# A change to a kernel

A Trainium2 kernel in Tile for eight cores. Each change is traced through the code before it is run; then its result is given, and at the end why.

## The inputs

From the reference program:

~~~python
kernel_name = 'mk_conv_preact_d1_conv_nchw512_483e7f'
_drawn_inputs = setup_float32
def setup_float32(seed: int = 0):
    np.random.seed(seed)
    _w = jnp.asarray
    def _rec_inputs():
        import jax
        import jax.numpy as jnp
        _gk = jax.random.key(0)
        x = -0.0006322 + 1.001 * jax.random.normal(jax.random.fold_in(_gk, 1), (2, 512, 53, 53), jnp.float32)
        return x
    x = _rec_inputs()
    def _L0_conv_setup():
        import jax, jax.numpy as jnp
        import numpy as np
        B, C, H, W = (2, 512, 53, 53)
        N_HEADS = 8
        D_HEAD = C // N_HEADS
        key = jax.random.key(0)
        k1, k2, k3, k4 = jax.random.split(key, 4)
        scale = D_HEAD ** (-0.5)
        return {'x': jax.random.normal(k1, (B, C, H, W), dtype=jnp.float32), 'w_in': jax.random.normal(k2, (3 * C, C), dtype=jnp.float32) * 0.02, 'pos_h': jax.random.normal(k3, (H, D_HEAD), dtype=jnp.float32) * scale, 'pos_w': jax.random.normal(k4, (W, D_HEAD), dtype=jnp.float32) * scale}
    _L0_conv_all = _L0_conv_setup()
    _L0_conv_in = {k: v for k, v in _L0_conv_all.items() if k in ('w_in', 'pos_h', 'pos_w', )}
    del _L0_conv_all
    return {
        "x": x,
        "L0_conv_w_in": _L0_conv_in["w_in"],
        "L0_conv_pos_h": _L0_conv_in["pos_h"],
        "L0_conv_pos_w": _L0_conv_in["pos_w"],
    }
def setup_float32(seed=0):
    import zlib
    import numpy as np
    out = dict(_drawn_inputs(seed))
    spreads = {}
    factors = {'L0_conv_pos_h': 8.0, 'L0_conv_pos_w': 8.0}
    for name, (base, spread) in spreads.items():
        noise = np.random.default_rng([zlib.crc32(name.encode()), seed]).standard_normal(out[name].shape)
        drawn = base * np.exp(spread * noise) if base else spread * noise
        out[name] = jnp.asarray(drawn.astype(out[name].dtype))
    for name, factor in factors.items():
        out[name] = (out[name] * factor).astype(out[name].dtype)
    return out
def setup_inputs():
    return {k: jnp.asarray(v).astype(jnp.bfloat16) for k, v in setup_float32(0).items()}
~~~

## The kernel

This version passes the check below.

~~~python
import concourse.bass as bass
from concourse import mybir
FP32 = mybir.dt.float32
BF16 = mybir.dt.bfloat16
ALU = mybir.AluOpType
ACTF = mybir.ActivationFunctionType
ET = mybir.EngineType
HW = 2809
HWP = 2816
NJ = 22
IB = [(0, 512), (512, 512), (1024, 512), (1536, 512), (2048, 505), (2553, 256)]
CH = [(0, 512), (512, 512), (1024, 512), (1536, 512), (2048, 512), (2560, 256)]
SHIFT = 44.0
DV = 1864
WARM = 6
def input_shard_spec():
    return {"x": ("core_a", None, None, None)}
def kernel(tc, ins, outs):
    nc = tc.nc
    x, w_in, pos_h, pos_w = ins["x"], ins["L0_conv_w_in"], ins["L0_conv_pos_h"], ins["L0_conv_pos_w"]
    out = outs[0]
    pid = nc.partition_id()
    xv = x[:, :, :, :].rearrange("b (t p) h w -> p (b t) (h w)", p=128)
    outv = out[:, :, :, :].rearrange("b (t p) h w -> p (b t) (h w)", p=128)
    hp = pid % 4
    with (
        tc.tile_pool(name="const", bufs=1) as cp,
        tc.tile_pool(name="big", bufs=1) as big,
        tc.tile_pool(name="ptile", bufs=31) as pp,
        tc.tile_pool(name="psum_s", bufs=12) as sp,
        tc.tile_pool(name="fin", bufs=1) as fin,
        tc.tile_pool(name="pss", bufs=2, space=bass.MemoryType.PSUM) as pss,
        tc.tile_pool(name="psb", bufs=1, space=bass.MemoryType.PSUM) as psb,
    ):
        evs = [big.tile([128, 8, n], BF16, name=f"ev{k}") for k, (_, n) in enumerate(IB)]
        r2 = cp.tile([128, 8, 2], FP32, name="r2")
        xt = big.tile([128, 4, HWP], BF16, name="xt")
        xo = big.tile([128, HW], BF16, name="xo")
        wrs = [pp.tile([128, 2, 512], BF16, name="P") for _ in range(2)]
        wr = [wrs[0][:, 0, :], wrs[0][:, 1, :], wrs[1][:, 0, :]]
        ph = cp.tile([53, 2, 64], BF16, name="ph")
        pw = cp.tile([53, 2, 64], BF16, name="pw")
        ident = cp.tile([128, 128], BF16, name="ident")
        gB = cp.tile([128, 128], FP32, name="gB")
        epst = cp.tile([128, 1], FP32, name="epst")
        vaug = big.tile([128, NJ, 2, 64], BF16, name="vaug")
        ones = cp.tile([128, 2, 64], BF16, name="ones")
        wT = big.tile([128, 4, 384], BF16, name="wT")
        wS = big.tile([128, 4, 384], BF16, name="wS")
        embT = big.tile([128, HWP], FP32, name="embT")
        phT = cp.tile([128, 53], FP32, name="phT")
        pwT = cp.tile([128, 53], FP32, name="pwT")
        qT = big.tile([128, HWP], BF16, name="qT")
        kT = big.tile([128, HWP], BF16, name="kT")
        bqv = cp.tile([128, 2], FP32, name="bqv")
        scr = pp.tile([128, 2, 512], BF16, name="P")[:].rearrange("p a b -> p (a b)")
        def B(i, shape, dt, name):
            return psb.tile(shape, dt, name=name, tag=f"b{i}")
        with tc.collective(replica_groups=[list(range(8))], shared_outs=[e[:] for e in evs] + [r2[:]], sems=7) as cc, \
                tc.manual_schedule(engines={ET.PE, ET.DVE, ET.Activation, ET.Pool}):
            nc.scalar.preload_act_table_set("natural_log_exp_and_others")
            nc.scalar.dma_start(out=ph[:], in_=pos_h[:, :].unsqueeze(1).broadcast_to([53, 2, 64]))
            nc.scalar.dma_start(out=pw[:], in_=pos_w[:, :].unsqueeze(1).broadcast_to([53, 2, 64]))
            nc.sync.dma_start(out=xo[:, 0:DV], in_=xv[:, bass.ds(hp, 1), 0:DV])
            nc.sync.dma_start(out=xo[:, DV:HW], in_=xv[:, bass.ds(hp, 1), DV:HW])
            for g in (1, 0, 2):
                nc.sync.dma_start(out=wr[g], in_=w_in[bass.ds(hp * 128 + g * 512, 128), :])
            nc.sync.dma_start(out=xt[:, :, 0:512], in_=xv[:, :, 0:512])
            nc.vector.memset(ident[:], 1.0)
            nc.vector.memset(gB[:], DV / (16.0 * HW))
            nc.vector.memset(epst[:], 1e-5)
            nc.vector.memset(ones[:], 1.0)
            nc.vector.memset(embT[:, HW:HWP], 0.0)
            nc.gpsimd.affine_select(out=ident[:], in_=ident[:], compare_op=ALU.is_equal, fill=0.0, base=0,
                                    pattern=[[-1, 128]], channel_multiplier=1)
            gBv = gB[:].rearrange("p (a b) -> p a b", b=16)
            nc.gpsimd.affine_select(out=gBv, in_=gBv, compare_op=ALU.is_ge, fill=0.0, base=0,
                                    pattern=[[-16, 8], [0, 16]], channel_multiplier=1)
            nc.gpsimd.affine_select(out=gBv, in_=gBv, compare_op=ALU.is_ge, fill=0.0, base=15,
                                    pattern=[[16, 8], [0, 16]], channel_multiplier=-1)
            nc.gpsimd.affine_select(out=ones[:, 1, :], in_=ones[:, 1, :], compare_op=ALU.is_ge, fill=0.0,
                                    base=HW - 128 * (NJ - 1) - 1, pattern=[[0, 64]], channel_multiplier=-1)
            for i, (src, dst) in enumerate(((ph, phT), (pw, pwT))):
                pt2 = B(i, [128, 1024], BF16, "ptp")
                nc.tensor.transpose(pt2[:, 0:53], src[:].rearrange("p a b -> p (a b)"), ident[0:53, 0:53])
                nc.scalar.activation(dst[:], pt2[:, 0:53], ACTF.Copy, scale=0.125)
            def emb_rows(r0, rn):
                nc.gpsimd.tensor_tensor(
                    out=embT[:, r0 * 53:(r0 + rn) * 53].rearrange("p (a b) -> p a b", b=53),
                    in0=phT[:, r0:r0 + rn].unsqueeze(2).broadcast_to([128, rn, 53]),
                    in1=pwT[:].unsqueeze(1).broadcast_to([128, rn, 53]), op=ALU.add)
            emb_rows(0, 10)
            emb_rows(10, 22)
            bst = cp.tile([128, 4, 6], FP32, name="bst")
            mv = cp.tile([128, 2], FP32, name="mv")
            asum = cp.tile([128, 2], FP32, name="asum")
            gst = cp.tile([128, 2], FP32, name="gst")
            mr = cp.tile([128, 2], FP32, name="mr")
            nv = cp.tile([128, 1], FP32, name="nv")
            rm = cp.tile([128, 4, 2], FP32, name="rm")
            mb = cp.tile([128, 4], BF16, name="mb")
            q4 = DV // 4
            for ci in range(4):
                nc.vector.bn_stats(bst[:, ci, :], xo[:, ci * q4:(ci + 1) * q4])
            nc.scalar.activation(scr[:, 0:HW - DV], xo[:, DV:HW], ACTF.Identity, scale=1.0 / DV, accum_out=asum[:, 0:1])
            nc.scalar.activation(scr[:, 0:HW - DV], xo[:, DV:HW], ACTF.Square, scale=DV ** -0.5, accum_out=asum[:, 1:2])
            nc.vector.bn_aggr(mv[:], bst[:].rearrange("p a b -> p (a b)"))
            nc.vector.scalar_tensor_tensor(out=mv[:, 1:2], in0=mv[:, 0:1], scalar=mv[:, 0:1], in1=mv[:, 1:2],
                                           op0=ALU.mult, op1=ALU.add)
            wtp = []
            for g in (1, 0, 2):
                pt = B(g, [128, 2, 4, 128], BF16, "wtp")
                for t in range(4):
                    nc.tensor.transpose(pt[:, 0, t, :], wr[g][:, t * 128:(t + 1) * 128], ident[:])
                wtp.append((g, pt))
            gp = B(3, [128, 512], FP32, "gp")
            nc.tensor.matmul(gp[:, 0:2], lhsT=gB[:], rhs=mv[:], start=True, stop=False)
            nc.tensor.matmul(gp[:, 0:2], lhsT=gB[:], rhs=asum[:], start=False, stop=True)
            nc.vector.tensor_copy(gst[:], gp[:, 0:2])
            nc.vector.scalar_tensor_tensor(out=nv[:], in0=gst[:, 0:1], scalar=gst[:, 0:1], in1=gst[:, 1:2],
                                           op0=ALU.mult, op1=ALU.subtract)
            nc.scalar.activation(nv[:], nv[:], ACTF.Ln, scale=-1.0, bias=epst[:])
            nc.scalar.activation(mr[:, 1:2], nv[:], ACTF.Exp, scale=-0.5)
            nc.vector.tensor_copy(mr[:, 0:1], gst[:, 0:1])
            for c0, cn in ((512, 1024), (1536, HW - 1536)):
                nc.vector.tensor_copy(xt[:, 0, c0:c0 + 1], gst[:, 0:1])
                nc.sync.dma_start(out=xt[:, :, c0:c0 + cn], in_=xv[:, :, c0:c0 + cn])
            inc = cc.remote_dma_broadcast_einops(r2[:], mr[:], remote_sem=cc.sems[6], repeat="R p f -> S p R f")
            cc.wait_inc(cc.sems[6], inc, acquire=[r2[:]])
            for g, pt in wtp:
                nc.vector.tensor_copy(wT[:, :, g * 128:(g + 1) * 128], pt[:, 0, :, :])
            wu = pss.tile([128, 2, 512], FP32, name="S")
            for _ in range(WARM):
                nc.tensor.matmul(wu[:, 0, :], lhsT=ident[:], rhs=xt[:, 0, 0:512], start=True, stop=True)
            nc.gpsimd.tensor_copy(rm[:], r2[:, bass.ds((pid // 4) * 4, 4), :])
            emb_rows(32, 21)
            nc.gpsimd.memset(xt[:, :, HW:HWP], 0.0)
            for t in range(4):
                if t == 3:
                    nc.scalar.activation(wS[:, t, 0:256], wT[:, t, 0:256], ACTF.Copy, scale=rm[:, t, 1:2])
                else:
                    nc.vector.tensor_scalar(wS[:, t, 0:256], wT[:, t, 0:256], rm[:, t, 1:2], None, op0=ALU.mult)
            nc.vector.tensor_scalar(mb[:], rm[:, :, 0], -1.0, None, op0=ALU.mult)
            nc.scalar.activation(wS[:, 3, 256:384], wT[:, 3, 256:384], ACTF.Copy, scale=rm[:, 3, 1:2])
            def mm_q(qp, c0, cn):
                for t in range(4):
                    nc.tensor.matmul(qp, lhsT=wS[:, t, 0:128], rhs=xt[:, t, c0:c0 + cn], start=(t == 0), stop=(t == 3))
            def mm_k(kp, c0, cn):
                for t in range(4):
                    nc.tensor.matmul(kp, lhsT=wS[:, t, 128:256], rhs=xt[:, t, c0:c0 + cn], start=(t == 0), stop=(t == 3))
            def ev_k(kp, c0, cn):
                nc.vector.scalar_tensor_tensor(out=kT[:, c0:c0 + cn], in0=kp, scalar=8.0, in1=embT[:, c0:c0 + cn],
                                               op0=ALU.mult, op1=ALU.add)
            def bias(bp, col, w0):
                for t in range(4):
                    nc.tensor.matmul(bp[:, 0:1], lhsT=wS[:, t, w0:w0 + 128], rhs=mb[:, t:t + 1], start=(t == 0), stop=(t == 3))
                nc.vector.tensor_copy(bqv[:, col:col + 1], bp[:, 0:1])
            def halves(w0, c, b, evac):
                c0, cn = CH[c]
                p = [None]
                def half(t0):
                    if t0 == 0:
                        p[0] = B(b() if callable(b) else b, [128, 512], FP32, "pj")
                    for t in (t0, t0 + 1):
                        nc.tensor.matmul(p[0][:, 0:cn], lhsT=wS[:, t, w0:w0 + 128], rhs=xt[:, t, c0:c0 + cn],
                                         start=(t == 0), stop=(t == 3))
                    did(0.53 * cn / 512, 1)
                    if t0:
                        evac(p[0][:, 0:cn], c0, cn)
                        dve(0.64, tm["pe"])
                return [lambda: half(0), lambda: half(2)]
            def ev_q(qp, c0, cn):
                nc.vector.tensor_scalar(qT[:, c0:c0 + cn], qp, bqv[:, 0:1], None, op0=ALU.add)
            vtile = {}
            def t_v(j):
                c, jj = divmod(j, 4)
                if jj == 0:
                    vtile[c] = B(free_bank(), [128, 4, 128], FP32, "vp")
                vp = vtile[c]
                for t in range(4):
                    nc.tensor.matmul(vp[:, jj, :], lhsT=xt[:, t, j * 128:(j + 1) * 128], rhs=wS[:, t, 256:384],
                                     start=(t == 0), stop=(t == 3))
                did(0.27, 1)
                if jj == 3 or j == NJ - 1:
                    n = jj + 1
                    nc.vector.tensor_copy(vaug[:, c * 4:c * 4 + n, :, :],
                                          vp[:, 0:n, :].rearrange("p a (h d) -> p a h d", h=2))
                    vready[c] = dve(0.6, tm["pe"])
            steps = []
            for k, (i0, n) in enumerate(IB):
                per = 2 if n == 256 else 1
                for j0 in range(0, NJ, per):
                    steps.append((k, j0, per))
            nst = len(steps)
            def paired(s):
                k, j0, per = steps[s]
                return (j0 // per) % 2 == 1 and j0 < NJ - 2 - (4 if k == len(IB) - 1 else 0)
            def covered(s):
                return paired(s) or (s + 1 < nst and steps[s + 1][0] == steps[s][0] and paired(s + 1))
            Pt, St, acc, lac = {}, {}, {}, {}
            def emit_S(s):
                k, j0, per = steps[s]
                i0, n = IB[k]
                S = pss.tile([128, 2, 512], FP32, name="S")
                for jj in range(per):
                    j = j0 + jj
                    for c in range(2):
                        for h in range(2):
                            o = slice(64 * h, 64 * h + 64)
                            nc.tensor.matmul(S[64 * c:64 * c + 64, h, jj * n:jj * n + n],
                                             lhsT=kT[o, j * 128 + 64 * c:j * 128 + 64 * c + 64],
                                             rhs=qT[o, i0:i0 + n], start=True, stop=True)
                P = pp.tile([128, 2, 512], BF16, name="P")
                nc.scalar.activation(P[:, :, 0:per * n], S[:, :, 0:per * n], ACTF.Exp, bias=-SHIFT)
                Pt[s] = P
            def emit_sum(s):
                k, j0, per = steps[s]
                m = IB[k][1] * per
                t = sp.tile([128, 2, 512], BF16, name="ps")
                nc.vector.tensor_tensor(out=t[:, :, 0:m], in0=Pt[s - 1][:, :, 0:m], in1=Pt[s][:, :, 0:m], op=ALU.add)
                St[s] = t
            def emit_av(s):
                k, j0, per = steps[s]
                n = IB[k][1]
                if j0 == 0:
                    acc[k] = [B(r, [128, 512], FP32, "acc") for r in range(2)]
                for jj in range(per):
                    j = j0 + jj
                    if k == len(IB) - 1:
                        for h in range(2):
                            nc.tensor.matmul(acc[k][0][64 * h:64 * h + 64, 0:n], lhsT=vaug[:, j, h, :],
                                             rhs=Pt[s][:, h, jj * n:jj * n + n], start=(j == 0), stop=(j == NJ - 1))
                        continue
                    for r in range(2):
                        rr = slice(64 * r, 64 * r + 64)
                        for h in range(2):
                            nc.tensor.matmul(acc[k][r][64 * h:64 * h + 64, 0:n], lhsT=vaug[rr, j, h, :],
                                             rhs=Pt[s][rr, h, jj * n:jj * n + n], start=(j == 0), stop=(j == NJ - 1))
            def emit_l(s):
                k, j0, per = steps[s]
                n = IB[k][1]
                single = not paired(s)
                src = Pt[s] if single else St[s]
                if k not in lac:
                    lac[k] = [B(2 + r, [128, 512], FP32, "lac") for r in range(2)]
                    first = True
                else:
                    first = False
                for u in range(per):
                    end = single and j0 + u == NJ - 1
                    if k == len(IB) - 1:
                        for h in range(2):
                            nc.tensor.matmul(lac[k][0][64 * h:64 * h + 64, 0:n], lhsT=ones[:, 1 if end else 0, :],
                                             rhs=src[:, h, u * n:u * n + n], start=(first and u == 0), stop=end)
                        continue
                    for r in range(2):
                        rr = slice(64 * r, 64 * r + 64)
                        for h in range(2):
                            nc.tensor.matmul(lac[k][r][64 * h:64 * h + 64, 0:n], lhsT=ones[rr, 1 if end else 0, :],
                                             rhs=src[rr, h, u * n:u * n + n], start=(first and u == 0), stop=end)
            fo, fl = {}, {}
            def join(dst, two, k):
                n = IB[k][1]
                t = fin.tile([128, 512], FP32, name=dst, bufs=2)
                yield 0.6, lambda: nc.vector.tensor_copy(t[:, 0:n], two[0][:, 0:n])
                yield 0.6, lambda: nc.vector.tensor_tensor(out=t[:, 0:n], in0=two[1][:, 0:n], in1=t[:, 0:n], op=ALU.add)
                (fo if dst == "o" else fl)[k] = t
            def fin_tasks(k):
                i0, n = IB[k]
                lastb = k == len(IB) - 1
                oin, ls = fo[k], fl[k]
                o = fin.tile([128, 512], FP32, name="o", bufs=2) if lastb else oin
                rc = fin.tile([128, 512], FP32, name="ls", bufs=2) if lastb else ls
                res = fin.tile([128, 512], BF16, name="res", bufs=2)
                def rec(a, b):
                    nc.vector.reciprocal(rc[:, a:b], ls[:, a:b])
                def mul():
                    nc.vector.tensor_tensor(out=o[:, 0:n], in0=oin[:, 0:n], in1=rc[:, 0:n], op=ALU.mult)
                def send():
                    nc.vector.scalar_tensor_tensor(out=res[:, 0:n], in0=o[:, 0:n], scalar=bqv[:, 1:2], in1=xo[:, i0:i0 + n],
                                                   op0=ALU.add, op1=ALU.add)
                    ev = evs[k]
                    inc = cc.remote_dma_broadcast_einops(ev[:], res[:, 0:n], remote_sem=cc.sems[k], repeat="R p f -> S p R f")
                    cc.wait_inc(cc.sems[k], inc, acquire=[ev[:]])
                    nc.sync.dma_start(out=outv[:, :, i0:i0 + n], in_=ev[:])
                if lastb:
                    def rec_last():
                        nc.scalar.activation(rc[:, 0:n], ls[:, 0:n], ACTF.Ln)
                        nc.scalar.activation(rc[:, 0:n], rc[:, 0:n], ACTF.Exp, scale=-1.0)
                    return [(0.0, rec_last), (0.35, mul), (0.35, send)]
                t = [(0.45, lambda a=a: rec(a, min(a + 64, n))) for a in range(0, n, 64)]
                return t + [(0.6, mul), (0.6, send)]
            kp = B(0, [128, 512], FP32, "kp")
            mm_k(kp[:, 0:256], 0, 256)
            ev_k(kp[:, 0:256], 0, 256)
            bias(B(3, [128, 512], FP32, "bp"), 0, 0)
            qp = B(1, [128, 512], FP32, "qp")
            mm_q(qp[:, 0:512], 0, 512)
            nc.scalar.activation(qT[:, 256:512], qp[:, 256:512], ACTF.Identity, bias=bqv[:, 0:1])
            nc.vector.tensor_scalar(qT[:, 0:256], qp[:, 0:256], bqv[:, 0:1], None, op0=ALU.add)
            kp = B(2, [128, 512], FP32, "kp")
            mm_k(kp[:, 0:256], 256, 256)
            emit_S(0)
            ev_k(kp[:, 0:256], 256, 256)
            emit_S(1)
            for t in range(3):
                nc.vector.tensor_scalar(wS[:, t, 256:384], wT[:, t, 256:384], rm[:, t, 1:2], None, op0=ALU.mult)
            SC, EX = 0.265, 0.904
            tm = {"pe": 0.0, "dve": 0.0, "mode": 0}
            te = {0: EX, 1: 2 * EX}
            vready = {}
            bq = [3, 0, 1, 2]
            cnt = [0]
            def free_bank():
                cnt[0] += 1
                return bq[(cnt[0] - 1) % 4]
            def did(cost, mode=0):
                tm["pe"] += cost + (0.106 if mode != tm["mode"] else 0.0)
                tm["mode"] = mode
            def dve(cost, after):
                tm["dve"] = max(tm["dve"], after + 0.15) + cost
                return tm["dve"] + 0.15
            def t_b():
                bias(B(free_bank(), [128, 512], FP32, "bp"), 1, 256)
                did(0.12, 1)
            proj = []
            def add(deadline, cost, fns):
                for i, fn in enumerate(fns):
                    proj.append((deadline + i, cost, fn))
            for c in range(1, 6):
                add(4 * c - 2.9, 0.55 * CH[c][1] / 512, halves(128, c, free_bank, ev_k))
            for j in range(NJ):
                add(20 + 0.25 * j, 0.27, [lambda j=j: t_v(j)])
            add(18, 0.55, halves(0, 1, free_bank, ev_q))
            add(26, 0.12, [t_b])
            proj.sort(key=lambda t: t[0])
            late = []
            avq, lq, finq = [], [], []
            lready = {}
            nav, nl = {}, {}
            for s2, (k, j0, per) in enumerate(steps):
                avq.append(s2)
                nav[k] = nav.get(k, 0) + 1
                if paired(s2) or not covered(s2):
                    lq.append(s2)
                    nl[k] = nl.get(k, 0) + 1
            avq.reverse()
            lq.reverse()
            afree = [0.0]
            lfree = [0.0]
            def done(k, cntr, free, dst, two):
                cntr[k] -= 1
                if cntr[k]:
                    return
                if k == len(IB) - 1:
                    (fo if dst == "o" else fl)[k] = two[0]
                else:
                    for c, fn in list(join(dst, two, k)):
                        fn()
                        free[0] = dve(c, tm["pe"])
                if free is afree and k + 2 < len(IB):
                    for fn in halves(0, k + 2, 0, ev_q):
                        late.append((22 * (k + 2) - 4, free[0], fn))
                if nav[k] == 0 and nl[k] == 0:
                    finq.extend(fin_tasks(k))
            def run_late():
                late.pop(0)[2]()
                if not late:
                    afree[0] = tm["dve"] + 0.15
            def acost(s2):
                k, j0, per = steps[s2]
                return 0.265 * per * IB[k][1] / 512
            def try_av(force=False):
                if not avq:
                    return None
                s2 = avq[-1]
                k, j0, per = steps[s2]
                if s2 not in te:
                    return None
                if not force and te[s2] + 0.15 > tm["pe"]:
                    return None
                if any(j // 4 not in vready for j in range(j0, j0 + per)):
                    return None
                if not force and ((k == 0 and vready[j0 // 4] > tm["pe"]) or (j0 == 0 and afree[0] > tm["pe"])):
                    return None
                if j0 == 0 and (proj or late):
                    return None
                return s2
            def try_l(force=False):
                if not lq:
                    return None
                s2 = lq[-1]
                if s2 not in te:
                    return None
                k = steps[s2][0]
                if k not in lac and (proj or (not force and lfree[0] > tm["pe"])):
                    return None
                r = lready.get(s2) if paired(s2) else te[s2] + 0.15
                if r is None or (not force and r > tm["pe"]):
                    return None
                return s2
            def run_av():
                s2 = avq.pop()
                emit_av(s2)
                k = steps[s2][0]
                did(acost(s2), 2 if k == len(IB) - 1 else 0)
                done(k, nav, afree, "o", acc[k])
            def run_l():
                s2 = lq.pop()
                emit_l(s2)
                k = steps[s2][0]
                did(acost(s2), 2 if k == len(IB) - 1 else 0)
                done(k, nl, lfree, "ls", lac[k])
            def sums(s):
                if s >= 0 and paired(s):
                    emit_sum(s)
                    lready[s] = dve(0.61, te[s])
            def fill(limit, s):
                while True:
                    a, l = try_av(), try_l()
                    if late and late[0][1] <= tm["pe"]:
                        if tm["pe"] + 0.74 > limit:
                            return
                        run_late()
                        continue
                    if proj:
                        if tm["pe"] + proj[0][1] + (0.1 if tm["mode"] else 0.2) > limit:
                            return
                        proj.pop(0)[2]()
                        continue
                    if a is None and l is None:
                        return
                    if l is not None and (a is None or l <= a):
                        if tm["pe"] + acost(l) > limit:
                            return
                        run_l()
                    else:
                        if tm["pe"] + acost(a) > limit:
                            return
                        run_av()
            for s in range(2, nst):
                sums(s - 2)
                npop = 0
                while finq and npop < 3 and tm["dve"] < te[s - 2] + 0.6:
                    c, fn = finq.pop(0)
                    fn()
                    tm["dve"] = max(tm["dve"], tm["pe"]) + c
                    npop += 1
                while proj and proj[0][0] <= s:
                    proj.pop(0)[2]()
                while late and late[0][0] <= s:
                    run_late()
                while avq and avq[-1] <= s - 29:
                    while late:
                        run_late()
                    if try_av(True) is None:
                        run_l()
                    else:
                        run_av()
                fill(te[s - 1] - SC - 0.25, s)
                emit_S(s)
                k, j0, per = steps[s]
                tm["pe"] = max(tm["pe"], te[s - 2] + 0.12)
                did(SC)
                te[s] = max(te[s - 1], tm["pe"] + 0.22) + 0.05 + 0.8333e-3 * 2 * per * IB[k][1]
            sums(nst - 2)
            sums(nst - 1)
            while finq:
                finq.pop(0)[1]()
            while avq or lq:
                a, l = try_av(True), try_l(True)
                if l is not None and (a is None or l <= a):
                    run_l()
                else:
                    run_av()
            while finq:
                finq.pop(0)[1]()
~~~

## The check

Each version is built for the chip and then run in the instruction-level simulator with its race detector on. The run must end, and the outputs must be finite and agree with the reference within bounds. A version can fail by a data race, a semaphore race, a deadlock, NaN or inf, wrong values, a read of memory that it has not written, or a refusal by the build. The simulator fills memory that was never written with NaN and refuses most reads of bytes that still belong to an earlier tile. Tile gives a tile its slot at its first write; tiles of one tag take their slots in the order in which the code first writes them, while other ready work may be reordered; a deadlock over slots is found when the kernel is built.

## Change 1, to the kernel above

~~~diff
--- before.py
+++ after.py
@@ -175,7 +175,7 @@
             def t_v(j):
                 c, jj = divmod(j, 4)
                 if jj == 0:
-                    vtile[c] = B(free_bank(), [128, 4, 128], FP32, "vp")
+                    vtile[c] = B(free_hi(), [128, 4, 128], FP32, "vp")
                 vp = vtile[c]
                 for t in range(4):
                     nc.tensor.matmul(vp[:, jj, :], lhsT=xt[:, t, j * 128:(j + 1) * 128], rhs=wS[:, t, 256:384],
@@ -263,7 +263,7 @@
                 n = IB[k][1]
                 t = fin.tile([128, 512], FP32, name=dst, bufs=2)
                 yield 0.6, lambda: nc.vector.tensor_copy(t[:, 0:n], two[0][:, 0:n])
-                yield 0.6, lambda: nc.vector.tensor_tensor(out=t[:, 0:n], in0=two[1][:, 0:n], in1=t[:, 0:n], op=ALU.add)
+                yield 0.85, lambda: nc.vector.tensor_tensor(out=t[:, 0:n], in0=two[1][:, 0:n], in1=t[:, 0:n], op=ALU.add)
                 (fo if dst == "o" else fl)[k] = t
             def fin_tasks(k):
                 i0, n = IB[k]
@@ -283,8 +283,9 @@
                     inc = cc.remote_dma_broadcast_einops(ev[:], res[:, 0:n], remote_sem=cc.sems[k], repeat="R p f -> S p R f")
                     cc.wait_inc(cc.sems[k], inc, acquire=[ev[:]])
                     nc.sync.dma_start(out=outv[:, :, i0:i0 + n], in_=ev[:])
-                if lastb:
+                if k >= len(IB) - 2:
                     def rec_last():
+                        te[max(te)] += 0.0 if lastb else 1.05
                         nc.scalar.activation(rc[:, 0:n], ls[:, 0:n], ACTF.Ln)
                         nc.scalar.activation(rc[:, 0:n], rc[:, 0:n], ACTF.Exp, scale=-1.0)
                     return [(0.0, rec_last), (0.35, mul), (0.35, send)]
@@ -314,6 +315,9 @@
             def free_bank():
                 cnt[0] += 1
                 return bq[(cnt[0] - 1) % 4]
+            def free_hi():
+                cnt[0] += 1
+                return 2 + cnt[0] % 2
             def did(cost, mode=0):
                 tm["pe"] += cost + (0.106 if mode != tm["mode"] else 0.0)
                 tm["mode"] = mode
@@ -321,7 +325,7 @@
                 tm["dve"] = max(tm["dve"], after + 0.15) + cost
                 return tm["dve"] + 0.15
             def t_b():
-                bias(B(free_bank(), [128, 512], FP32, "bp"), 1, 256)
+                bias(B(free_hi(), [128, 512], FP32, "bp"), 1, 256)
                 did(0.12, 1)
             proj = []
             def add(deadline, cost, fns):
@@ -330,13 +334,15 @@
             for c in range(1, 6):
                 add(4 * c - 2.9, 0.55 * CH[c][1] / 512, halves(128, c, free_bank, ev_k))
             for j in range(NJ):
-                add(20 + 0.25 * j, 0.27, [lambda j=j: t_v(j)])
+                add(28.5 + 0.45 * j, 0.27, [lambda j=j: t_v(j)])
             add(18, 0.55, halves(0, 1, free_bank, ev_q))
-            add(26, 0.12, [t_b])
+            add(39.5, 0.55, halves(0, 2, free_hi, ev_q))
+            add(42, 0.12, [t_b])
             proj.sort(key=lambda t: t[0])
             late = []
             avq, lq, finq = [], [], []
             lready = {}
+            ldone = set()
             nav, nl = {}, {}
             for s2, (k, j0, per) in enumerate(steps):
                 avq.append(s2)
@@ -358,9 +364,9 @@
                     for c, fn in list(join(dst, two, k)):
                         fn()
                         free[0] = dve(c, tm["pe"])
-                if free is afree and k + 2 < len(IB):
-                    for fn in halves(0, k + 2, 0, ev_q):
-                        late.append((22 * (k + 2) - 4, free[0], fn))
+                if free is afree and k + 3 < len(IB):
+                    for fn in halves(0, k + 3, 0, ev_q):
+                        late.append((22 * (k + 3) - 5, free[0], fn))
                 if nav[k] == 0 and nl[k] == 0:
                     finq.extend(fin_tasks(k))
             def run_late():
@@ -383,7 +389,7 @@
                     return None
                 if not force and ((k == 0 and vready[j0 // 4] > tm["pe"]) or (j0 == 0 and afree[0] > tm["pe"])):
                     return None
-                if j0 == 0 and (proj or late):
+                if j0 == 0 and (late or (proj and proj[0][0] < 28)):
                     return None
                 return s2
             def try_l(force=False):
@@ -407,12 +413,18 @@
                 done(k, nav, afree, "o", acc[k])
             def run_l():
                 s2 = lq.pop()
+                if paired(s2):
+                    ldone.add(s2)
                 emit_l(s2)
                 k = steps[s2][0]
                 did(acost(s2), 2 if k == len(IB) - 1 else 0)
                 done(k, nl, lfree, "ls", lac[k])
             def sums(s):
                 if s >= 0 and paired(s):
+                    while len(St) - len(ldone) >= 11:
+                        while proj:
+                            proj.pop(0)[2]()
+                        run_l()
                     emit_sum(s)
                     lready[s] = dve(0.61, te[s])
             def fill(limit, s):
@@ -453,10 +465,9 @@
                 while avq and avq[-1] <= s - 29:
                     while late:
                         run_late()
-                    if try_av(True) is None:
-                        run_l()
-                    else:
-                        run_av()
+                    while try_av(True) is None:
+                        proj.pop(0)[2]()
+                    run_av()
                 fill(te[s - 1] - SC - 0.25, s)
                 emit_S(s)
                 k, j0, per = steps[s]
~~~

### Trace

1. The hunks, in the diff's order.
 - `t_v` takes its PSUM tile from `free_hi()`, so tags b2/b3.
 - `join`: a modelled cost becomes 0.85; the operands are unchanged.
 - `fin_tasks`: block 4 (n=505) now uses `rec_last` on ScalarE, which also edits `te`.
 - `free_hi` returns 2 or 3; `t_b` uses it.
 - `proj`: t_v deadlines 28.5+0.45j; q chunk 2 at 39.5/40.5 on b2/b3; t_b at 42. `ldone` is new.
 - `late` now carries q chunk k+3 in b0, deadline 22(k+3)-5.
 - `try_av`: block starts are allowed while only late-deadline projections remain.
 - `run_l` counts `ldone`; `sums` forces `run_l` at 11 outstanding sums (tag ps, 12 slots).
 - The forced loop pops `proj` instead of running `run_l`.

2. Banks handed out. `cnt` after the K chunks 1..5 and q1 is 6, giving banks 3,0,1,2,3,0. Sorted deadlines near the end are 17.1 (K5 half), 18 (q1 half), 18.1, 19: the two open groups sit in b3 and b0, so neither allocation waits on the other. Then `2 + cnt[0] % 2` with cnt=7.. gives the v chunks 3,2,3,2,3,2, q2 bank 3 (cnt 13) and t_b bank 2. The last t_v deadline is 28.5+0.45·21 = 37.95, below 39.5, so no v tile is open when q2 begins, and q2 closes at 40.5 before t_b at 42. No tag is re-requested while its own group is half emitted.

3. Can `acc[0]` in b0/b1 collide with pending projections? `if j0 == 0 and (late or (proj and proj[0][0] < 28))` lets it open only when every remaining item has deadline ≥ 28. Those are t_v, q2 and t_b, all on b2/b3. The accumulation group in b0/b1 stays open across them, and the `start=True` matmuls of v clear bits only in their own bank, since the Trainium skill's PSUM page puts the zero region at one bank times the written quadrants. Closed.

4. Can `lac` in b2/b3 open while v or q2 still needs those banks? `try_l` returns None on `k not in lac and (proj or ...)`, forced or not. The new direct `run_l` in `sums` first does `while proj: proj.pop(0)[2]()`. Closed by that inner loop.

5. Row tiles. acc and lac matmuls with K=64 use rows 64r and target bank r or 2+r, and S puts head h in its own bank. The newly interleaved full-row projections write b2/b3 while acc is in b0/b1. No bank is written by two different row tiles in one live tile; successive tiles of a tag, the unread `wu` apart, are separated by their evacuation.

6. Is qT written before S reads it? q1: deadlines 18/19, used at step 22. q2: 39.5/40.5 popped by s=41, used at 44. q3 arises when AV block 0 finishes. `avq[-1] <= s - 29` forces step 21 by s=50; the deadline of 61 precedes step 66. q4: AV step 43 by s=72, deadline 83, read at 88. q5: step 65 by s=94, deadline 105, read at 110. Block 4 covers columns 2048..2552 (chunk 4), and block 5 covers 2553..2808 from chunks 4 and 5. All are written first.

7. `late` in b0: `halves(0, k + 3, 0, ev_q)` is appended after the o-join of acc[k] has been emitted, and acc[k+1] is refused until `late` is empty. The forced loop also runs `while late: run_late()` before each AV. The b0 sequence is acc[k], join, pj, evacuation, acc[k+1]: a consistent program order.

8. Forced loop: can `proj.pop(0)` meet an empty list? `try_av(True)` is None only through a missing `te` (s2 ≤ s-29, present), missing `vready`, or a block start with late or early projections. Late is drained just before; with proj empty, all six `vready` entries exist. At s=29, AV 0 needs only vready[0]. No failure.

9. Sum tiles: before a sum, `len(St) - len(ldone) >= 11` runs l until at most 10 are outstanding, so at most 11 of 12 slots are live. First trip: sums 1,3,..,19 and 23 make 11, so at s=27 (sum 25) proj is drained and l(1) is emitted. Could the forced l name an unemitted sum or P? `lq` is ascending and unread emitted sums exist, so its head lies at or before an emitted step. Closed.

10. P tiles, 31 slots: at emit_S(s), AV ≤ s-29 is emitted. Singles 20 and 21 of a block are also read by l, and the old fallback `run_l()` is gone. Does the sum guard suffice? Before sum number m, ldone ≥ m-10. The second sum of block 2 is s=47, m=21, so ldone ≥ 11, which includes l(23) and therefore singles 20 and 21. This runs at s=49 = 20+29. The same arithmetic for block 3 gives s=113 at loop 115 = 86+29. Block 4's singles 108/109 would matter only at step 139, and nst is 121. About 28 old P tiles plus the new one fit in 31.

11. fin tiles, two slots each: join k needs fin k-2 emitted first. fin 0 is queued by about s=50; block 2's last P is step 65, so its joins cannot be emitted before about s=66. fin 0 has ten tasks, up to three per step, gated by `tm["dve"] < te[s - 2] + 0.6`. The modelled vector load over those 16 steps is near 14 to 15 µs against roughly 14.5, which looks tight. However, AV is still up to 29 steps behind at s=50 and PE has only about 0.2 µs per step to catch up, so the joins of block 2 come well after 66. Later blocks have more room. The exact clock cannot be fully replayed by hand; a small doubt stays.

12. rec_last for block 4: `rc` is `ls` there, an SBUF fp32 tile already written by join, so Ln and Exp run in place, each elementwise, and `mul` then takes two SBUF inputs starting at partition 0. ls is a sum of positive exponentials. Block 5 already takes the same path with the same kind of values. The preloaded set `natural_log_exp_and_others` holds both functions, as the Trainium skill's ScalarE page says. `te[max(te)] += ...` edits an existing key of the model.

13. bqv column 1: `send` of block 0 follows l of block 0, which needs `proj` empty, so t_b has been emitted. No collective call or semaphore index is altered.

14. Weighing: bank reuse, qT order, sum and P slots all close on explicit guards. The riskiest new access is acc[0] opening in b0/b1 while projections remain; it is closed by `proj[0][0] < 28` together with `free_hi`. The residual risk is a slot deadlock in the fin pool from pacing (step 11). The forecast is a pass.

Verdict before the run: it passes the check (chance of passing: 87 in 100).

### Result

The version passed the check.

## Why change 1 passed

A near version deadlocked:

~~~text
concourse.bass_interp.DeadlockException: Deadlock detected!
Tile ps_620 (needed by I-621, InstTensorTensor from kernel.py::220) is waiting for a slot of tag 'ps' (without tag= or offset=, a tile's tag is its name) of pool 'psum_s' (bufs=12); all of that tag's slots are held by ps_299, ps_318, ps_337, ps_359, ps_378, ps_400, ps_422, ps_446, ps_475, ps_504, ps_562, ps_591.
Tile pj_770 (needed by I-771, InstMatmult from kernel.py::165) is waiting for a slot of tag 'b3' of pool 'psb' (bufs=1); all of that tag's slots are held by vp_593.
If the tiles on a line above must be live at the same time, raise bufs= for their tag or give some of them another tag.
[cut]
~~~

From that version to this one:

~~~diff
--- before.py
+++ after.py
@@ -343,4 +343,5 @@
             avq, lq, finq = [], [], []
             lready = {}
+            ldone = set()
             nav, nl = {}, {}
             for s2, (k, j0, per) in enumerate(steps):
@@ -413,4 +414,6 @@
             def run_l():
                 s2 = lq.pop()
+                if paired(s2):
+                    ldone.add(s2)
                 emit_l(s2)
                 k = steps[s2][0]
@@ -419,4 +422,8 @@
             def sums(s):
                 if s >= 0 and paired(s):
+                    while len(St) - len(ldone) >= 11:
+                        while proj:
+                            proj.pop(0)[2]()
+                        run_l()
                     emit_sum(s)
                     lready[s] = dve(0.61, te[s])
~~~

The place that could most easily have broken is the twelve-slot tag `ps`. Moving `t_v`, q chunk 2 and `t_b` to deadlines between 28.5 and 42 keeps `proj` non-empty longer, and `try_l` opens no `lac` while `proj` remains, so no sum tile is read and freed. Block 0 makes ten sums and block 1 adds steps 23 and 25; the thirteenth, step 27, has no slot.

The near version shows this: twelve `ps` tiles held, `ps_620` waiting in `InstTensorTensor`, and `pj_770` waiting for b3, held by `vp_593`. The likely cycle under `manual_schedule` is that the sum stands on VectorE ahead of the `tensor_copy` that evacuates `vp_593`; the projection's matmul stands on TensorE ahead of the `emit_l` matmuls, which alone free a `ps` slot.

The passing version puts `while len(St) - len(ldone) >= 11` before `emit_sum`. It drains `proj`, then calls `run_l()`, so every projection and the oldest reader precede the sum in emission order, and at most 11 of 12 slots are live. The rule comes from the code and the message: where the reader that frees a slot stands, in the manual order, behind work that waits for something standing behind the write that needs the slot, that reader must be emitted before the write, or the cycle be broken in another way: by emitting the awaited work before the write, raising `bufs=` for the tag or giving some of its tiles another tag. The failing build gives no program, so nothing reaches a chip.

The trace in hindsight. The forecast was right. Step 9 decided it, with step 4's `while proj: proj.pop(0)[2]()`; step 14 instead ranked `acc[0]` as the riskiest access.

Step 10 is false in "before sum number m, ldone ≥ m-10" and "The second sum of block 2 is s=47, m=21". Sum m is made with m-1 entries in `St` and at most 10 outstanding, so the bound is m-11; step 47 is the 22nd sum. The bound of 11 finished reads, and so the conclusion on singles 20 and 21, stands.

Step 11 rested on an estimated clock; the pass settles that the fin slots do not deadlock in this build.

To carry over. When projections are postponed in a manually ordered schedule, count how many tiles of a fixed-slot tag are written before the first reader that the postponed work blocks, and check that this reader is emitted before the write that needs one slot too many.
